# A change to a kernel

A Trainium2 kernel in raw Bass. Each change is traced through the code before it is run; then its result is given, and at the end why.

## The inputs

From the reference program:

~~~python
kernel_name = 'mk_gnn_ffn_d1_gnn_r16_8a17b1'
~~~

The reference program's inputs, by name, type and shape:

~~~text
x: float32 [6250, 256]
src: int32 [100000]
dst: int32 [100000]
L0_gnn_W_in: float32 [256, 256]
L0_gnn_b_in: float32 [256]
L0_gnn_Wl: float32 [4, 256, 256]
L0_gnn_bl: float32 [4, 256]
L0_gnn_Wg: float32 [4, 256, 256]
L0_gnn_bg: float32 [4, 256]
L0_gnn_gamma: float32 [4, 256]
L0_gnn_beta: float32 [4, 256]
L0_ffn_Wr: float32 [256, 8]
L0_ffn_br: float32 [8]
L0_ffn_W1: float32 [8, 256, 512]
L0_ffn_b1: float32 [8, 512]
L0_ffn_W2: float32 [8, 512, 256]
L0_ffn_b2: float32 [8, 256]
L0_ffn_gamma: float32 [256]
L0_ffn_beta: float32 [256]
~~~

## The kernel

This version passes the check below. Parts that the changes do not touch are left out, as marked.

~~~python
import concourse.bass as bass
from concourse import mybir
from contextlib import ExitStack
F32 = mybir.dt.float32
F16 = mybir.dt.float16
BF16 = mybir.dt.bfloat16
F8 = mybir.dt.float8e4
I32 = mybir.dt.int32
I16 = mybir.dt.int16
U32 = mybir.dt.uint32
U16 = mybir.dt.uint16
U8 = mybir.dt.uint8
ALU = mybir.AluOpType
ACT = mybir.ActivationFunctionType
AX = mybir.AxisListType.X
ds = bass.ds
P = 128
N = 6250
NE = 100000
D = 256
KC = D // P
T = -(-N // P)
LAST = N - (T - 1) * P
NB = -(-NE // P)
CH = -(-NB // P)
WIN = 18
STEP_LO, STEP_HI = 13, 17
SLOTS = STEP_HI + WIN
PAIRS = T // 2
COLS = -(-NB // WIN) * WIN
# ... lines 31 to 41 left out
RING = 3
LOOP = (T - 1) // RING
LAYERS = 4
SEVEN = 7
assert T % SEVEN == 0
EX, FF, TOP = 8, 512, 2
FC = FF // P
PADDST = (T + 1) * P - P // 2 + 8
EPS = 1e-5
SPAN = 30000.0
ROWNORM = 16.0
CAPACITY = float(-(-N * 5 // (4 * EX)))
# ... lines 54 to 59 stand in the diff
    eng.wait_ge(sem, value)
    eng.nop(nofuse=True)
class Steps:
    def __init__(self, eng, sem):
        self.eng, self.sem, self.base, self.k = eng, sem, 0, 0
    def at(self, base):
        self.base, self.k = base, 0
    def done(self, ins):
        ins.then_inc(self.sem, 1)
        self.k += 1
    def wait(self):
        self.eng.wait_ge(self.sem, self.base + self.k)
    def hold(self):
        hold(self.eng, self.sem, self.base + self.k)
def build(nc, x, src, dst, W_in, b_in, Wl, bl, Wg, bg, gamma, beta, Wr, br, W1, b1, W2, b2, fgamma, fbeta, out):
# ... lines 75 to 79 left out
    with ctx:
        def sb(name, shape, dt=F32):
            return ctx.enter_context(nc.sbuf_tensor(name, shape, dt))
        def sem(name):
            return ctx.enter_context(nc.semaphore(name))
        tab = sb("tab", [P, 2 * T, 2 * D], F16)
        tabf = tab[:, :, :].rearrange("p t f -> p (t f)").bitcast(F32)
        X = tabf[:, 0:T * D].rearrange("p (t f) -> p t f", f=D)
        H = tabf[:, T * D:].rearrange("p (t f) -> p t f", f=D)
# ... lines 89 to 94 left out
        at = [0]
        def part(region, words, size):
# ... lines 97 to 99 left out
        def scratch(words, place=None):
            return part(spare if place is None else place, words, T * D)
# ... lines 102 to 104 left out
        src_int = scratch(COLS).bitcast(I32)
        part_int = scratch(COLS).bitcast(I32)
        field = scratch(COLS).bitcast(I32)
        lane = scratch(COLS).bitcast(I32)
        block_max = scratch(CH)
        before = scratch(T)
        first = tabf[:, 0:T * D]
        at[0] = 0
# ... lines 113 to 124 stand in the diff
        startf = sb("startf", [1, T])
        stepf = sb("stepf", [1, PAIRS])
        steps = sb("steps", [1, PAIRS], I32)
        RW = 11136
        region = sb("region", [P, RW])
        at[0] = 0
# ... lines 131 to 137 left out
        at[0] = 0
# ... lines 139 to 142 left out
        LW = 2 * LAYERS * KC * D + 2 * D
# ... lines 144 to 147 left out
        bias = later[:, LW - D:LW]
        at[0] = 0
# ... lines 150 to 157 left out
        at[0] = 0
        Abuf = work((RING + 1) * T * P // 4)
        A_s = Abuf.bitcast(F8).rearrange("p (a m s) -> p a m s", m=T, s=P)
        A32_s = Abuf.bitcast(I32).rearrange("p (a w) -> p a w", a=RING + 1)
        AG_s = Abuf.bitcast(BF16).rearrange("p (a m s) -> p a m s", m=T, s=P)
        U = work(RING * D).rearrange("p (a f) -> p a f", f=D)
        uT = work(D).bitcast(F16).rearrange("p (a k n) -> p a k n", k=KC, n=P)
# ... lines 165 to 170 stand in the diff
        xb = work(RING * D).rearrange("p (a f) -> p a f", f=D)
        bg_s = region[:, RW - LAYERS * D:RW].rearrange("p (l f) -> p l f", f=D)
        assert at[0] <= RW and LAYERS * D == (RING + 1) * D
        Wsq = U[:, 0:KC, :]
        xnb = sb("xnb", [P, D])
        xnT = sb("xnT", [P, KC, P])
        iota = sb("iota", [P, P], F16)
        rep = sb("rep", [P, P, WIN], F16)
        iota_w = sb("iota_w", [P, W], I16)
        ident = sb("ident", [P, P])
        mean_w = sb("mean_w", [P, P])
        mean_last = sb("mean_last", [P, P])
        ones = sb("ones", [P, P])
# ... lines 184 to 186 left out
        group_base = sb("group_base", [P, FIELDS])
        valid = sb("valid", [P, T])
        eps_c = sb("eps_c", [P, 1])
# ... lines 190 to 198 stand in the diff
        root = sb("root", [P, T])
        dinv = sb("dinv", [P, T])
        gmax = sb("gmax", [P, 2 * LAYERS])
# ... lines 202 to 213 left out
        mv_all = sb("mv_all", [P, T, 2])
        rstd_all = sb("rstd_all", [P, T])
        st = sb("st", [P, 6])
        mv = sb("mv", [P, 2])
# ... lines 218 to 225 left out
        rs = sb("rs", [P, 1])
# ... lines 227 to 231 left out
        rscal = sb("rscal", [1, 3, 4])
        topi = sb("topi", [1, EX], U32)
        topw = sb("topw", [P, TOP])
        b1_s = sb("b1_s", [P, TOP, FC])
        fgam = sb("fgam", [P, D])
        fbet = sb("fbet", [P, D])
        bank = [ctx.enter_context(nc.psum_tensor(f"bank{i}", [P, 512], F32)) for i in range(8)]
        T3 = [bank[i][:, 0:D].rearrange("p (k n) -> p k n", k=KC) for i in range(8)]
# ... lines 240 to 293 left out
        a_in = [sem(f"a_in{a}") for a in range(RING + 1)]
# ... lines 295 to 314 left out
        x2_in = [sem(f"x2_in{u}") for u in range(RING)]
# ... lines 316 to 323 left out
        dve_route = sem("dve_route")
        exp_asked = sem("exp_asked")
        exp_done = sem("exp_done")
# ... lines 327 to 338 stand in the diff
        y_taken = sem("y_taken")
        dve_ffn = sem("dve_ffn")
        fvar_ready = sem("fvar_ready")
        pool_ffn = sem("pool_ffn")
        frstd_ready = sem("frstd_ready")
        out_ready = sem("out_ready")
        out_out = [sem(f"out_out{u}") for u in range(RING)]
# ... lines 346 to 349 left out
        CF = 8
        OUT_PER = [16 * (LOOP + 1), 16 * LOOP, 16 * LOOP]
        def spans(f):
            return f * PK, min(PK, T - f * PK)
        def tiles(eng, step, n0):
            step(n0, 0, 0, RING)
# ... lines 356 to 361 stand in the diff
                    step(i * RING + u, i, u, P)
            step(T - 1, LOOP, 0, LAST)
        def columns_all(step):
            step(0, 0, 0)
            for i in range(MLOOP):
                for k in range(1, 2 * MG + 1):
                    step(i * (2 * MG) + k, k, i)
# ... lines 369 to 380 left out
        def _(sp):
            full = (CH - 1) * P * P
            rest = (NE - full) // P
            for h in range(2):
                sp.sem_inc(a_written[h], 16)
            for u in range(RING):
                sp.sem_inc(out_out[u], 16)
            sp.sem_inc(g_written, 16 * PLANES)
# ... lines 389 to 396 left out
            sp.dma_start(bin_s[:], b_in.rearrange("(o f) -> o f", o=1).to_broadcast([P, D])).then_inc(wts_in, 16)
            for s, v in ((gam, gamma), (bet, beta), (blg, bl), (bg_s, bg)):
                for l in range(LAYERS):
                    sp.dma_start(s[:, l, :], v[l:l + 1, :].to_broadcast([P, D])).then_inc(wts_in, 16)
            sp.dma_start(Wr_s[:], Wr.rearrange("(k p) e -> p k e", p=P)).then_inc(wts_in, 16)
            sp.dma_start(br_s[:], br.rearrange("(o e) -> o e", o=1)).then_inc(wts_in, 16)
            sp.dma_start(fgam[:], fgamma.rearrange("(o f) -> o f", o=1).to_broadcast([P, D])).then_inc(wts_in, 16)
            sp.dma_start(fbet[:], fbeta.rearrange("(o f) -> o f", o=1).to_broadcast([P, D])).then_inc(wts_in, 16)
# ... lines 405 to 407 left out
            sp.dma_start(X[0:LAST, T - 1, :], x[(T - 1) * P:N, :]).then_inc(x_in, 16)
            def write(h, m0, width):
                sp.wait_ge(staged, m0 + width + 1)
                sp.dma_start(A[:, :, ds(m0, width), :].rearrange("t p m s -> p t (m s)"),
                             stage32[h][:, :, 0:width, :].rearrange("p t m s -> p t (m s)")).then_inc(a_written[h], 16)
# ... lines 413 to 421 left out
            def fast():
                layer_weights()
                def one(l, n0, last):
                    def load(n, t, i, a):
                        sp.wait_ge(agg_done, n + 1)
                        sp.dma_start(A32_s[:, a, :],
                                     A[ds(t, 1), :, :, :].rearrange("o p m s -> (o p) (m s)")).then_inc(a_in[a], 16)
# ... lines 429 to 451 left out
            with sp.Else():
                general()
            sp.wait_ge(top_ready, 1)
# ... lines 455 to 465 stand in the diff
            tiles3(sp, store)
            for u in range(RING):
                sp.wait_ge(out_out[u], OUT_PER[u] + 16)
        @block.gpsimd
        def _(pool):
            own = Steps(pool, pool_step)
# ... lines 472 to 474 left out
            pool.sem_inc(raw_set, 1)
# ... lines 476 to 479 left out
            pool.sem_inc(raw_set, 1)
            nc.gpsimd.affine_select(out=ident[:], in_=ident[:], compare_op=ALU.not_equal, fill=1.0, base=0,
                                    pattern=[[-1, P]], channel_multiplier=1).then_inc(const_set, 1)
            nc.gpsimd.affine_select(out=valid[:, T - 1:T], in_=valid[:, T - 1:T], compare_op=ALU.is_ge, fill=0.0,
                                    base=LAST - 1, pattern=[[0, 1]], channel_multiplier=-1).then_inc(const_set, 1)
# ... lines 485 to 493 left out
            nc.gpsimd.memset(ones[:], 1.0).then_inc(const_set, 1)
            nc.gpsimd.memset(one_b[:], 1.0).then_inc(const_set, 1)
            nc.gpsimd.memset(zero_b[:], 0.0).then_inc(const_set, 1)
            nc.gpsimd.memset(half_c[:], -0.5).then_inc(const_set, 1)
# ... lines 498 to 513 stand in the diff
            own = Steps(dve, dve_setup)
            def magnitude(to, of):
                own.done(v.scalar_tensor_tensor(out=to, in0=of, scalar=-1.0, in1=of, op0=ALU.mult, op1=ALU.max))
            dve.sem_inc(u_ready, RING)
            dve.sem_inc(x1_ready, RING)
            dve.sem_inc(g_masked, 1)
            dve.sem_inc(out_ready, SUP)
# ... lines 521 to 532 left out
            dve.sem_inc(before_set, 1)
# ... lines 534 to 580 left out
            def relative(m):
                start = dve.value_load(starts[0:1, m:m + 1], min_val=0, max_val=COLS - WIN)
                v.tensor_scalar(drel[m % 2][:], dstf[:, ds(start, WIN)], tile_base[:, m:m + 1], None,
                                ALU.subtract).then_inc(drel_ready, 1)
# ... lines 585 to 591 left out
            def hots(m, k, i):
                x_own.at(m * CX)
                if m % 2 == 0:
                    first_block[0] = dve.value_load(starts[0:1, m:m + 1], min_val=0,
                                                    max_val=COLS - (SLOTS if m < T - 1 else WIN))
# ... lines 597 to 599 left out
                for at, j in enumerate(slots):
                    if m > 1:
                        dve.wait_ge(hot_used, freed(m, j))
                    v.tensor_scalar(hot_s[:, j, :], iota_w[:, 0:WP], src_col[:, ds(first_block[0] + j, 1)],
                                    src_w[:, ds(first_block[0] + j, 1)], ALU.is_equal, ALU.mult).then_inc(hot_ready, 1)
# ... lines 605 to 729 left out
            v.reciprocal(wscale[:], wbound[:]).then_inc(wscale_set, 1)
# ... lines 731 to 739 left out
            dve.sem_inc(wx_ready, 1)
# ... lines 741 to 743 left out
            def moments(t):
# ... lines 745 to 750 left out
                v.tensor_copy(mv_all[:, t, :], mv2[:]).then_inc(var2_ready, 1)
            def normal(t):
# ... lines 753 to 759 left out
                add_rows(t, Zg).then_inc(xsum, 1)
            def one(l, n0, last):
# ... lines 762 to 767 left out
                def step(n, t, i, a):
                    tile_own.at(n * CT)
                    tile_own.done(v.tensor_tensor(hs, tab[:, here + t, 0:D], tab[:, here + t, D:2 * D], ALU.add))
                    dve.wait_ge(lo_ready, n + 1)
                    tile_own.done(v.tensor_tensor(acc_s, acc[a][:, 0:D], lo_f[:, a, :], ALU.add))
                    tile_own.wait()
                    tile_own.done(v.tensor_scalar(Q, acc_s, c_read[:, ds(t, 1)], None, ALU.mult))
                    tile_own.wait()
                    v.scalar_tensor_tensor(out=U[:, 0, :], in0=hs, scalar=c_own[:, ds(t, 1)], in1=Q, op0=ALU.mult,
                                           op1=ALU.add).then_inc(u_ready, 1)
                    late = last and a < RING
                    if late:
                        moments(t - 1)
                    dve.wait_ge(uT_copied, n + 2)
                    v.tensor_tensor(uT[:, 1, :, :], T3[3], uT[:, 0, :, :], ALU.subtract).then_inc(uT_split, 1)
                    if late:
                        normal(t - 1)
                    dve.wait_ge(mm_done, n + 1)
                    tile_own.done(v.scalar_tensor_tensor(out=Z, in0=bank[4][:, 0:D], scalar=c_back[:, ds(n, 1)],
                                                         in1=bias[:], op0=ALU.mult, op1=ALU.add))
                    tile_own.wait()
                    tile_own.done(v.tensor_scalar(Zn, Z, 0.0, None, ALU.max))
                    tile_own.hold()
                    tile_own.done(v.bn_stats(st[:], Zn))
                    tile_own.hold()
                    v.bn_aggr(mv[:], st[:]).then_inc(var_ready, 1)
                    dve.wait_ge(std_ready, n + 1)
                    tile_own.done(v.reciprocal(rs[:], sd[:]))
                    tile_own.wait()
                    tile_own.done(v.tensor_scalar(Z, Zn, mv[:, 0:1], rs[:], ALU.subtract, ALU.mult))
                    tile_own.wait()
                    tile_own.done(v.tensor_tensor(Zg, Z, gam[:, l, :], ALU.mult))
                    tile_own.wait()
                    assert tile_own.k == CT
                    v.tensor_tensor(hf, Zg, bet[:, l, :], ALU.add).then_inc(h_ready, 1)
                    dve.wait_ge(h_ready, n + 1)
                    if not last:
                        add_rows(t, hf)
                        low(n, there + t, hf, n + T, hi_ready)
                        return
                    u = (a + 1) % RING if a < RING else 0
                    dve.wait_ge(x2_in[u], 16 * (i + 2) if a == RING - 1 else 16 * (i + 1))
                    v.tensor_tensor(H[:, t, :], hf, xb[:, u, :], ALU.add).then_inc(x1_ready, 1)
# ... lines 811 to 814 left out
                if not last:
                    dve.wait_ge(tab_ready, (l + 2) * T)
                    dve.sem_inc(hsum_ready, 1)
            layers(dve, one)
# ... lines 819 to 824 stand in the diff
            own.wait()
            def softmax(a, b, width, k):
                own.done(v.reduce_max(rscal[:, k, 0:1], a, AX))
                own.wait()
                v.tensor_scalar(rscal[:, k, 1:2], rscal[:, k, 0:1], -1.0, None, ALU.mult).then_inc(exp_asked, 1)
                dve.wait_ge(exp_done, k + 1)
                own.done(v.reciprocal(rscal[:, k, 3:4], rscal[:, k, 2:3]))
# ... lines 832 to 837 left out
            own.done(v.reciprocal(sc, ld))
# ... lines 839 to 841 left out
            own.done(v.tensor_tensor(e2, rw, sw, ALU.mult))
            own.wait()
            softmax(e2, ex, EX, 1)
# ... lines 845 to 905 stand in the diff
            for s in (staged, words_ready, uT_copied, uT_split, g_words, g_staged):
                act.sem_inc(s, 1)
            def unpack(m, k, i):
# ... lines 909 to 920 left out
            def h0(t):
                hold(act, in_mm, t + 1)
                a.activation(X[:, t, :], bank[7][:, 0:D], ACT.Copy).then_inc(h0_ready, 1)
            def extract(m, k, i):
                act.wait_ge(xvar_ready, m + 1)
                a.activation(xsd[:], xmv[:, 1:2], ACT.Sqrt, bias=eps_c[:]).then_inc(xstd_ready, 1)
                if k:
                    act.wait_ge(xnT_done, m)
                    a.activation(xnT[:], T3[4], ACT.Copy).then_inc(xnT_copied, 1)
                    unpack(m - 1, k - 1, i)
                hold(act, xscale_ready, m + 1)
                a.activation(xnb[:], X[:, m, :], ACT.Identity, scale=xrs[:], bias=xnb_bias[:]).then_inc(xn_ready, 1)
# ... lines 933 to 942 left out
            a.activation(xnT[:], T3[4], ACT.Copy).then_inc(xnT_copied, 1)
            h0(T - 1)
            act.wait_ge(sqrt_asked, 1)
            a.activation(nstd[:], nmax[:, 0:1], ACT.Sqrt).then_inc(sqrt_done, 1)
# ... lines 947 to 966 left out
            a.activation(root[:], degp[:], ACT.Sqrt).then_inc(sqrt_done, 1)
            def high(n, to, h, at, asked, done):
                act.wait_ge(asked, n + 1)
                a.activation(tab[:, to, 0:D], h, ACT.Copy, scale=c_write[:, ds(at, 1)]).then_inc(done, 1)
# ... lines 971 to 973 left out
            with act.Fori(0, T // SEVEN) as i:
                for k in range(SEVEN):
                    t = i * SEVEN + k
                    a.activation(tab[:, T + t, 0:D], X[:, t, :], ACT.Copy, scale=c_write[:, ds(t, 1)]).then_inc(hi0_ready, 1)
            act.wait_ge(wscale_set, 1)
            for l in range(LAYERS):
                a.activation(Wx[:, 0, l, :, :], Wl_s[:, l, :, :], ACT.Copy, scale=wscale[:, l:l + 1]).then_inc(whi_done, 1)
            act.wait_ge(wx_ready, 1)
            def spread(t):
                act.wait_ge(var2_ready, t + 1)
                a.activation(sd2[:], mv_all[:, t, 1:2], ACT.Sqrt, bias=eps_c[:]).then_inc(std2_ready, 1)
            def one(l, n0, last):
                there = (l & 1) * T
                act.wait_ge(mean_done, l + 1)
                a.activation(mean_s, T3[5], ACT.Copy).then_inc(mean_copied, 1)
                def step(n, t, i, s):
                    act.wait_ge(agg_done, n + RING + 1)
                    a.activation(lo_f[:, s, :], acc[s][:, D:2 * D], ACT.Copy).then_inc(lo_ready, 1)
                    act.wait_ge(uT_done, n + 1)
                    a.activation(uT[:, 0, :, :], T3[3], ACT.Copy).then_inc(uT_copied, 1)
                    if last and s < RING:
                        spread(t - 1)
                    act.wait_ge(var_ready, n + 1)
                    a.activation(sd[:], mv[:, 1:2], ACT.Sqrt, bias=eps_c[:]).then_inc(std_ready, 1)
                    if not last:
                        high(n, there + t, hf, n + T, h_ready, hi_ready)
                tiles(act, step, n0)
# ... lines 1001 to 1030 stand in the diff
            pe.sem_inc(g_used, WIN)
            pe.sem_inc(agg_done, RING)
            pe.sem_inc(g_deg, 1)
            pe.sem_inc(plane_used, 1)
            pe.sem_inc(deg_done, MG + 1)
            pe.wait_ge(const_set, CONSTS)
            for s in range(2):
# ... lines 1038 to 1041 left out
                if s == 0:
                    pe.wait_ge(before_set, 1)
                    mm(bank[4][0:1, 0:T], ones[:, 0:1], before[:], start=True, stop=True).then_inc(starts_sum, 1)
# ... lines 1045 to 1075 left out
            def turn(t):
                pe.wait_ge(xn_ready, t + 1)
                for k in range(KC):
                    ins = nc.tensor.transpose(T3[4][:, k, :], xnb[:, k * P:(k + 1) * P], ident[:])
                ins.then_inc(xnT_done, 1)
# ... lines 1081 to 1104 left out
            mm(bank[4][:, 0:1], ones[:], bad[:], start=True, stop=True).then_inc(bad_sum, 1)
# ... lines 1106 to 1132 left out
            def turn_u(n):
                pe.wait_ge(u_ready, RING + n + 1)
# ... lines 1135 to 1146 left out
            def mean(l):
# ... lines 1148 to 1152 left out
                if l == 0:
                    pe.wait_ge(wmax_set, 1)
                    mm(bank[6][:, 0:LAYERS], ones[:], wbound[:], start=True, stop=True).then_inc(wsum_done, 1)
# ... lines 1156 to 1189 left out
            def general():
                def layer(l, here):
# ... lines 1192 to 1194 left out
                    def step(n, t, i, a):
                        pe.wait_ge(u_ready, n + 1)
                        for k in range(PLANES):
                            pe.wait_ge(plane_in, (n * PLANES + k + 1) * 16)
                            for m in range(T):
                                ins = mm(acc[a][:, :], AG_s[:, 0, m, :], tab[:, here + m, :],
                                         start=k == 0 and m == 0, stop=k == PLANES - 1 and m == T - 1)
                            ins.then_inc(plane_used, 1)
                        pe.wait_ge(plane_used, (n + 1) * PLANES + 1)
                        pe.sem_inc(agg_done, 1)
                        turn_u(n)
                        product_u(n, l)
                    tiles(pe, step, l * T)
                for l in range(LAYERS):
                    layer(l, (l + 1) % 2 * T)
            with pe.If(f == 0):
# ... lines 1211 to 1216 stand in the diff
            ins.then_inc(xmean_done, 1)
            pe.wait_ge(xmean_copied, 1)
            for k in range(KC):
                ins = mm(bank[5][0:1, 0:EX], mcol[:, k:k + 1], Wr_s[:, k, :], start=k == 0, stop=k == KC - 1)
# ... lines 1221 to 1270 stand in the diff
        "L0_ffn_gamma", "L0_ffn_beta"]
def kernel(**inputs):
    import numpy as np
# ... lines 1274 to 1285 left out
~~~

## The check

Each version is built for the chip and then run in the instruction-level simulator with its race detector on. The run must end, and the outputs must be finite and agree with the reference within bounds. A version can fail by a data race, a semaphore race, a deadlock, NaN or inf, wrong values, a read of memory that it has not written, or a refusal by the build. The simulator fills memory that was never written with NaN and refuses most reads of bytes that still belong to an earlier tile.

## Change 1, to the kernel above

~~~diff
--- before.py
+++ after.py
@@ -54,6 +54,10 @@
 DIV = -(-2048 // LANES)
 CONSTS = 12
 SUP = RING
+GR = LOOP + 1
+ZSCALE = 1024.0
+TINY = 1e-15
+SCAN = 512
 TURN_AT, PRODUCT_AT = 0, 8
 BEFORE_T, BEFORE_MM = 14, 24
 def hold(eng, sem, value):
@@ -113,12 +117,15 @@
         W1_s = scratch(TOP * KC * FF, first).rearrange("p (k f) -> p k f", f=FF)
         W2_s = scratch(TOP * FC * D, first).rearrange("p (a c f) -> p a c f", a=TOP, c=FC)
         SUPW = SUP * P
-        gT = scratch(TOP * FC * SUPW, first).rearrange("p (f n) -> p f n", f=TOP * FC)
-        xfT = scratch(KC * SUPW, first).rearrange("p (k n) -> p k n", k=KC)
+        W1x = scratch(TOP * KC * FF, first).bitcast(F16).rearrange("p (a k f) -> p a k f", a=2, f=FF)
+        W2x = scratch(TOP * FC * D, first).bitcast(F16).rearrange("p (b a c f) -> p b a c f", b=2, a=TOP, c=FC)
+        xfT = scratch(2 * KC * SUPW, first).bitcast(F16).rearrange("p (b a k n) -> p b a k n", b=2, a=2, k=KC)
+        xf_s = scratch(2 * SUP * D, first).rearrange("p (u f) -> p u f", f=D)
         b2_s = scratch(TOP * D, first).rearrange("p (a f) -> p a f", a=TOP)
         b2c = scratch(D, first)
         dstf = sb("dstf", [P, COLS])
         srcf = sb("srcf", [P, COLS])
+        scan_s = [dstf[:, 0:SCAN], srcf[:, 0:SCAN]]
         src_col = sb("src_col", [P, COLS])
         src_w = sb("src_w", [P, COLS])
         starts = sb("starts", [1, T], I32)
@@ -165,6 +172,9 @@
         at[0] += (RING + 1) * D
         Wl_s = region[:, at[0]:at[0] + LAYERS * KC * D].rearrange("p (l k f) -> p l k f", l=LAYERS, k=KC)
         at[0] -= (RING + 1) * D
+        gT = region[:, at[0]:at[0] + RING * SUPW].rearrange("p (b n) -> p b n", n=SUPW)
+        gx = Abuf[:, 0:2 * TOP * FC * SUPW].bitcast(F16).rearrange("p (b a f n) -> p b a f n", b=2, a=2, n=SUPW)
+        assert RING * SUPW <= (RING + 4) * D
         lo_f = work((RING + 1) * D).rearrange("p (a f) -> p a f", f=D)
         acc_s, hs, Q, Z, Zn, Zg, hf = (work(D) for _ in range(7))
         mean_s = work(D).rearrange("p (k n) -> p k n", k=KC)
@@ -190,9 +200,19 @@
         half_c = sb("half_c", [P, 1])
         Win_s = sb("Win_s", [P, KC, D])
         bin_s = sb("bin_s", [P, D])
-        blg = sb("blg", [P, LAYERS, D])
-        gam = sb("gam", [P, LAYERS, D])
-        bet = sb("bet", [P, LAYERS, D])
+        layer_rows = sb("layer_rows", [P, 3 * LAYERS, D])
+        blg, gam, bet = (layer_rows[:, k * LAYERS:(k + 1) * LAYERS, :] for k in range(3))
+        xfb = layer_rows[:, 0:3 * SUP, :]
+        e_lim = sb("e_lim", [P, 3 * EX])
+        e_root = sb("e_root", [P, 3 * EX])
+        e_bound = sb("e_bound", [P, 2 * EX])
+        e_tab = sb("e_tab", [P, 5, EX])
+        e_sel = sb("e_sel", [P, TOP, 5])
+        e_reach = sb("e_reach", [P, TOP])
+        e_most = sb("e_most", [P, 2])
+        g_scale = sb("g_scale", [P, TOP])
+        y_scale = sb("y_scale", [P, 1])
+        idle_gelu = sb("idle_gelu", [1, 1])
         bad = sb("bad", [P, 1])
         flag = sb("flag", [1, 1], I32)
         degp = sb("degp", [P, T])
@@ -327,12 +347,28 @@
         top_ready = sem("top_ready")
         w_ready = sem("w_ready")
         w_spread = sem("w_spread")
-        w1_in = sem("w1_in")
+        scan_in = [sem(f"scan_in{b}") for b in range(2)]
+        scan_done = sem("scan_done")
+        lim_set = sem("lim_set")
+        lim_sum = sem("lim_sum")
+        lim_root = sem("lim_root")
+        sel_ready = sem("sel_ready")
+        g_scale_set = sem("g_scale_set")
+        w1_in = [sem(f"w1_in{a}") for a in range(TOP)]
+        b2_in = sem("b2_in")
         w2_in = sem("w2_in")
+        w1_high = sem("w1_high")
+        w1_split = sem("w1_split")
+        w2_high = sem("w2_high")
+        w2_split = sem("w2_split")
         ew_ready = sem("ew_ready")
         xf_ready = sem("xf_ready")
         xfT_done = sem("xfT_done")
         xfT_copied = sem("xfT_copied")
+        xfT_split = sem("xfT_split")
+        pre_done = sem("pre_done")
+        g_high = sem("g_high")
+        g_split = sem("g_split")
         up_done = sem("up_done")
         gelu_done = sem("gelu_done")
         down_done = sem("down_done")
@@ -356,6 +392,10 @@
             with eng.Fori(0, LOOP) as i:
                 for a in range(RING):
                     step(n0 + (i * RING + a + 1), i * RING + a + 1, i, a)
+        def rows(t):
+            return P if t < T - 1 else LAST
+        def in_group(i):
+            return min(SUP, T - i * SUP) if 0 <= i < GR else 0
         def tiles3(eng, step):
             with eng.Fori(0, LOOP) as i:
                 for u in range(RING):
@@ -455,11 +495,12 @@
             chosen = [sp.value_load(topi[0:1, a:a + 1], min_val=0, max_val=EX - 1) for a in range(TOP)]
             for a, e in enumerate(chosen):
                 sp.dma_start(W1_s[:, a * KC:(a + 1) * KC, :],
-                             W1[ds(e, 1), :, :].rearrange("o (k p) f -> p (o k) f", p=P)).then_inc(w1_in, 16)
-                sp.dma_start(b1_s[:, a, :], b1[ds(e, 1), :].rearrange("o (p c) -> (o p) c", c=FC)).then_inc(w1_in, 16)
+                             W1[ds(e, 1), :, :].rearrange("o (k p) f -> p (o k) f", p=P)).then_inc(w1_in[a], 16)
+                sp.dma_start(b1_s[:, a, :], b1[ds(e, 1), :].rearrange("o (p c) -> (o p) c", c=FC)).then_inc(w1_in[a], 16)
+            for a, e in enumerate(chosen):
+                sp.dma_start(b2_s[:, a, :], b2[ds(e, 1), :].to_broadcast([P, D])).then_inc(b2_in, 16)
             for a, e in enumerate(chosen):
                 sp.dma_start(W2_s[:, a, :, :], W2[ds(e, 1), :, :].rearrange("o (p c) f -> p (o c) f", c=FC)).then_inc(w2_in, 16)
-                sp.dma_start(b2_s[:, a, :], b2[ds(e, 1), :].to_broadcast([P, D])).then_inc(w2_in, 16)
             def store(t, i, u, r):
                 sp.wait_ge(out_ready, t + SUP + 1)
                 sp.dma_start(out[ds(t * P, r), :], xb[0:r, u, :]).then_inc(out_out[u], 16)
@@ -498,16 +539,77 @@
             nc.gpsimd.iota(rep[:], pattern=[[1, P], [0, WIN]], base=0, channel_multiplier=0,
                            allow_small_or_imprecise_dtypes=True).then_inc(const_set, 1)
             pool.wait_ge(tab_ready, T)
+            width = SCAN // EX
+            pieces = [w.rearrange("e (p c) f -> p e (c f)", p=P)[:, :, c * width:(c + 1) * width]
+                      for w in (W1, W2) for c in range(D * FF // P // width)]
+            each = len(pieces) // 2
+            def fetch(c):
+                if c > 1:
+                    pool.wait_ge(scan_done, c - 1)
+                if c < len(pieces):
+                    nc.gpsimd.dma_start(scan_s[c % 2].rearrange("p (e c) -> p e c", e=EX),
+                                        pieces[c]).then_inc(scan_in[c % 2], 16)
+                else:
+                    nc.gpsimd.dma_start(scan_s[c % 2][:, 0:EX * FC].rearrange("p (e c) -> p e c", c=FC),
+                                        b1.rearrange("e (p c) -> p e c", c=FC)).then_inc(scan_in[c % 2], 16)
+            def square(x):
+                own.done(nc.gpsimd.tensor_tensor(x, x, x, ALU.mult))
+                own.hold()
+            def total(sums, width, to):
+                while width > 1:
+                    width //= 2
+                    own.hold()
+                    own.done(nc.gpsimd.tensor_tensor(to if width == 1 else sums[:, :, 0:width], sums[:, :, 0:width],
+                                                     sums[:, :, width:2 * width], ALU.add))
+            sums = [w[:, 0:SCAN].rearrange("p (e c) -> p e c", e=EX) for w in (src_col, src_w)]
+            for m in sums:
+                own.done(nc.gpsimd.memset(m, 0.0))
+            own.wait()
+            fetch(0)
+            for c in range(len(pieces)):
+                fetch(c + 1)
+                m = sums[c // each]
+                hold(pool, scan_in[c % 2], (c // 2 + 1) * 16)
+                square(scan_s[c % 2])
+                if c:
+                    pool.wait_ge(scan_done, c)
+                nc.gpsimd.tensor_tensor(m, m, scan_s[c % 2].rearrange("p (e c) -> p e c", e=EX),
+                                        ALU.add).then_inc(scan_done, 1)
+            hold(pool, scan_done, len(pieces))
+            hold(pool, scan_in[0], (len(pieces) // 2 + 1) * 16)
+            for k, m in enumerate(sums):
+                total(m, width, e_lim[:, k * EX:(k + 1) * EX].unsqueeze(2))
+            square(scan_s[0][:, 0:EX * FC])
+            total(scan_s[0][:, 0:EX * FC].rearrange("p (e c) -> p e c", c=FC), FC, e_lim[:, 2 * EX:].unsqueeze(2))
+            own.wait()
+            pool.sem_inc(lim_set, 1)
             def again(t, i, u, r):
                 hold(pool, x1_ready, t + 1)
                 nc.gpsimd.dma_start(xb[0:r, u, :], x[ds(t * P, r), :]).then_inc(x2_in[u], 16)
             tiles3(pool, again)
-            def rsqrt(t, i, u, r):
+            def rsqrt(t):
+                r = rows(t)
                 hold(pool, fvar_ready, t + 1)
                 nc.gpsimd.tensor_scalar(sd[0:r, :], mv[0:r, 1:2], EPS, 1.0, ALU.add, ALU.mult).then_inc(pool_ffn, 1)
                 hold(pool, pool_ffn, t + 1)
                 nc.gpsimd.tensor_tensor(rs[0:r, :], sd[0:r, :], half_c[0:r, :], ALU.pow).then_inc(frstd_ready, 1)
-            tiles3(pool, rsqrt)
+            def residuals(t):
+                r = rows(t)
+                if t >= 3 * SUP:
+                    pool.wait_ge(y_taken, t - 3 * SUP + 1)
+                hold(pool, xf_ready, t + 1)
+                nc.gpsimd.tensor_tensor(xfb[0:r, t % (3 * SUP), :], xf_s[0:r, t % (2 * SUP), :], b2c[0:r, :],
+                                        ALU.add).then_inc(pre_done, 1)
+                nc.gpsimd.tensor_tensor(H[0:r, t, :], H[0:r, t, :], fbet[0:r, :], ALU.add).then_inc(pre_done, 1)
+            hold(pool, ew_ready, 1)
+            for t in range(2 * SUP):
+                residuals(t)
+            for i in range(GR + 1):
+                for u in range(SUP):
+                    if 0 <= (i - 1) * SUP + u < T:
+                        rsqrt((i - 1) * SUP + u)
+                    if (i + 2) * SUP + u < T:
+                        residuals((i + 2) * SUP + u)
         @block.vector
         def _(dve):
             v = nc.vector
@@ -819,6 +921,19 @@
             dve.wait_ge(xsum, T)
             dve.sem_inc(hsum_ready, 1)
             own = Steps(dve, dve_route)
+            dve.wait_ge(lim_root, 1)
+            own.done(v.tensor_scalar(e_bound[:], e_root[:, 0:2 * EX], TINY, None, ALU.max))
+            own.wait()
+            own.done(v.tensor_copy(e_tab[:, 4, :], e_bound[:, EX:2 * EX]))
+            own.done(v.scalar_tensor_tensor(out=e_tab[:, 3, :], in0=e_bound[:, 0:EX], scalar=ROWNORM,
+                                            in1=e_root[:, 2 * EX:3 * EX], op0=ALU.mult, op1=ALU.add))
+            own.done(v.tensor_scalar(e_tab[:, 2, :], e_bound[:, 0:EX], 1.0 / (SPAN * ZSCALE), None, ALU.mult))
+            own.wait()
+            own.done(v.tensor_tensor(e_tab[:, 3, :], e_tab[:, 3, :], e_tab[:, 4, :], ALU.mult))
+            own.done(v.tensor_scalar(e_bound[:], e_bound[:], 1.0 / SPAN, None, ALU.mult))
+            own.wait()
+            own.done(v.reciprocal(e_tab[:, 0:2, :].rearrange("p a e -> p (a e)"), e_bound[:]))
+            own.wait()
             dve.wait_ge(logits_done, 1)
             lg, ex, rw, ld, sc, sw, e2, t8 = (ra[:, k, :] for k in range(8))
             own.done(v.tensor_tensor(lg, bank[5][0:1, 0:EX], br_s[:], ALU.add))
@@ -845,61 +960,128 @@
             own.done(v.max(t8, ex))
             own.wait()
             v.max_index(topi[:], t8, ex).then_inc(top_ready, 1)
+            def choose(a):
+                e = dve.value_load(topi[0:1, a:a + 1], min_val=0, max_val=EX - 1)
+                v.tensor_copy(e_sel[:, a, :].unsqueeze(2), e_tab[:, :, ds(e, 1)]).then_inc(sel_ready, 1)
+            def xf(t):
+                r = rows(t)
+                if t >= 2 * SUP:
+                    dve.wait_ge(xfT_done, t - 2 * SUP + 1)
+                    dve.wait_ge(pre_done, 2 * (t - 2 * SUP) + 1)
+                v.tensor_scalar(xf_s[0:r, t % (2 * SUP), :], H[0:r, t, :], mv_all[0:r, t, 0:1], rstd_all[0:r, t:t + 1],
+                                ALU.subtract, ALU.mult).then_inc(xf_ready, 1)
+            def xf_low(t):
+                i, u, r = t // SUP, t % SUP, rows(t)
+                dve.wait_ge(xfT_copied, t + 1)
+                v.scalar_tensor_tensor(out=xfT[:, i % 2, 1, :, u * P:u * P + r], in0=T3[3 + u % 2][:, :, 0:r],
+                                       scalar=ZSCALE, in1=xfT[:, i % 2, 0, :, u * P:u * P + r], op0=ALU.mult,
+                                       op1=ALU.subtract).then_inc(xfT_split, 1)
+            for u in range(SUP):
+                xf(u)
             softmax(t8[:, 0:TOP], ra[:, 9, 0:TOP], TOP, 2)
             dve.sem_inc(w_ready, 1)
+            dve.wait_ge(top_ready, 1)
+            for a in range(TOP):
+                choose(a)
+            for u in range(SUP):
+                xf_low(u)
             dve.wait_ge(w_spread, 1)
             own.done(v.tensor_copy(topw[:], bank[5][:, 0:TOP]))
             own.wait()
-            route_own, own = own, Steps(dve, dve_ffn)
-            def xf(t, u, r):
-                v.tensor_scalar(U[0:r, u, :], H[0:r, t, :], mv_all[0:r, t, 0:1], rstd_all[0:r, ds(t, 1)], ALU.subtract,
-                                ALU.mult).then_inc(xf_ready, 1)
-            def result(t, i, u, r):
-                own.at(t * CF)
-                own.done(v.tensor_scalar(Zn[0:r], H[0:r, t, :], mv_all[0:r, t, 0:1], rstd_all[0:r, ds(t, 1)],
-                                         ALU.subtract, ALU.mult))
+            dve.wait_ge(sel_ready, TOP)
+            own.done(v.tensor_tensor(e_reach[:], e_sel[:, :, 3], topw[:], ALU.mult))
+            own.wait()
+            own.done(v.reduce_max(e_most[:, 0:1], e_reach[:], AX))
+            own.wait()
+            own.done(v.tensor_scalar(e_most[:, 1:2], e_most[:, 0:1], 1.0 / SPAN, None, ALU.mult))
+            own.done(v.tensor_scalar(y_scale[:], e_most[:, 0:1], 1.0 / SPAN, 1.0 / SPAN, ALU.mult, ALU.mult))
+            own.wait()
+            own.done(v.reciprocal(e_most[:, 0:1], e_most[:, 1:2]))
+            own.wait()
+            v.scalar_tensor_tensor(out=g_scale[:], in0=topw[:], scalar=e_most[:, 0:1], in1=e_sel[:, :, 4], op0=ALU.mult,
+                                   op1=ALU.mult).then_inc(g_scale_set, 1)
+            dve.wait_ge(g_scale_set, 1)
+            def w1_low(a):
+                for k in range(a * KC, (a + 1) * KC):
+                    dve.wait_ge(w1_high, k + 1)
+                    v.scalar_tensor_tensor(out=W1x[:, 1, k, :], in0=W1_s[:, k, :], scalar=e_sel[:, a, 0:1],
+                                           in1=W1x[:, 0, k, :], op0=ALU.mult, op1=ALU.subtract).then_inc(w1_split, 1)
+            def w2_low(a):
+                dve.wait_ge(w2_high, a + 1)
+                v.scalar_tensor_tensor(out=W2x[:, 1, a, :, :], in0=W2_s[:, a, :, :], scalar=e_sel[:, a, 1:2],
+                                       in1=W2x[:, 0, a, :, :], op0=ALU.mult, op1=ALU.subtract).then_inc(w2_split, 1)
+            def g_low(i, f):
+                q, w = i * TOP * FC + f, in_group(i) * P if in_group(i) == SUP else LAST
+                dve.wait_ge(g_high, q + 1)
+                v.scalar_tensor_tensor(out=gx[:, i % 2, 1, f, 0:w], in0=gT[:, q % RING, 0:w],
+                                       scalar=g_scale[:, f // FC:f // FC + 1], in1=gx[:, i % 2, 0, f, 0:w], op0=ALU.mult,
+                                       op1=ALU.subtract).then_inc(g_split, 1)
+            def gathered(t):
+                u, r = t % SUP, rows(t)
                 dve.wait_ge(down_done, t + 1)
-                own.done(v.tensor_tensor(Z[0:r], bank[5 + u][0:r, 0:D], b2c[0:r, :], ALU.add))
-                own.wait()
-                own.done(v.tensor_tensor(Zg[0:r], Z[0:r], Zn[0:r], ALU.add))
-                own.hold()
+                dve.wait_ge(pre_done, 2 * t + 1)
+                v.scalar_tensor_tensor(out=Zg[0:r], in0=bank[5 + u][0:r, 0:D], scalar=y_scale[0:r, :],
+                                       in1=xfb[0:r, t % (3 * SUP), :], op0=ALU.mult, op1=ALU.add).then_inc(y_taken, 1)
+                hold(dve, y_taken, t + 1)
                 own.done(v.bn_stats(st[0:r, :], Zg[0:r]))
                 own.hold()
                 v.bn_aggr(mv[0:r, :], st[0:r, :]).then_inc(fvar_ready, 1)
+            def result(t):
+                i, u, r = t // SUP, t % SUP, rows(t)
+                dve.wait_ge(fvar_ready, t + 1)
+                own.done(v.scalar_tensor_tensor(out=Z[0:r], in0=Zg[0:r], scalar=mv[0:r, 0:1], in1=fgam[0:r, :],
+                                                      op0=ALU.subtract, op1=ALU.mult))
+                own.wait()
                 dve.wait_ge(frstd_ready, t + 1)
-                own.done(v.tensor_scalar(Z[0:r], Zg[0:r], mv[0:r, 0:1], rs[0:r, :], ALU.subtract, ALU.mult))
-                own.wait()
-                own.done(v.tensor_tensor(Zn[0:r], Z[0:r], fgam[0:r, :], ALU.mult))
-                own.wait()
-                own.done(v.tensor_tensor(Zg[0:r], Zn[0:r], fbet[0:r, :], ALU.add))
-                own.wait()
-                assert own.k == CF - 1
+                dve.wait_ge(pre_done, 2 * t + 2)
                 dve.wait_ge(out_out[u], (i + 1) * 16)
-                own.done(v.tensor_tensor(xb[0:r, u, :], Zg[0:r], H[0:r, t, :], ALU.add))
-                own.wait()
-                dve.sem_inc(out_ready, 1)
+                v.scalar_tensor_tensor(out=xb[0:r, u, :], in0=Z[0:r], scalar=rs[0:r, :], in1=H[0:r, t, :], op0=ALU.mult,
+                                       op1=ALU.add).then_inc(out_ready, 1)
+            w1_low(0)
             for u in range(SUP):
-                xf(u, u, P)
-            dve.wait_ge(w2_in, 16 * 2 * TOP)
-            for a in range(TOP):
-                route_own.done(v.tensor_scalar(W2_s[:, a, :, :], W2_s[:, a, :, :], topw[:, a:a + 1], None, ALU.mult))
-            route_own.done(v.tensor_scalar(b2c[:], b2_s[:, 0, :], topw[:, 0:1], None, ALU.mult))
-            route_own.wait()
-            route_own.done(v.scalar_tensor_tensor(out=b2c[:], in0=b2_s[:, 1, :], scalar=topw[:, 1:2], in1=b2c[:],
-                                            op0=ALU.mult, op1=ALU.add))
-            route_own.wait()
-            dve.sem_inc(ew_ready, 1)
-            with dve.Fori(0, LOOP - 1) as i:
-                for u in range(SUP):
-                    dve.wait_ge(xfT_done, i * SUP + u + 1)
-                    xf((i + 1) * SUP + u, u, P)
-                for u in range(SUP):
-                    result(i * SUP + u, i, u, P)
-            dve.wait_ge(xfT_done, T - SUP)
-            xf(T - 1, 0, LAST)
-            for u in range(SUP):
-                result(T - 1 - SUP + u, LOOP - 1, u, P)
-            result(T - 1, LOOP, 0, LAST)
+                xf(SUP + u)
+            w1_low(1)
+            dve.wait_ge(b2_in, 16 * TOP)
+            own.done(v.tensor_scalar(b2c[:], b2_s[:, 0, :], topw[:, 0:1], None, ALU.mult))
+            own.wait()
+            v.scalar_tensor_tensor(out=b2c[:], in0=b2_s[:, 1, :], scalar=topw[:, 1:2], in1=b2c[:],
+                                   op0=ALU.mult, op1=ALU.add).then_inc(ew_ready, 1)
+            def ffn(i):
+                def mine(f):
+                    if i < GR:
+                        g_low(i, f)
+                def before(u, step):
+                    if u < in_group(i - 1):
+                        step((i - 1) * SUP + u)
+                def after(u):
+                    if u < in_group(i + 1):
+                        xf_low((i + 1) * SUP + u)
+                    if u < in_group(i + 2):
+                        xf((i + 2) * SUP + u)
+                mine(0)
+                mine(1)
+                if in_group(i - 2) == SUP:
+                    gathered((i - 1) * SUP - 1)
+                mine(2)
+                if in_group(i - 2) == SUP:
+                    result((i - 1) * SUP - 1)
+                before(0, gathered)
+                after(0)
+                mine(3)
+                before(0, result)
+                mine(4)
+                mine(5)
+                before(1, gathered)
+                after(1)
+                mine(6)
+                before(1, result)
+                mine(7)
+                after(2)
+                if i == 0:
+                    for a in range(TOP):
+                        w2_low(a)
+            for i in range(GR + 1):
+                ffn(i)
         @block.scalar
         def _(act):
             a = nc.scalar
@@ -1001,30 +1183,53 @@
                 if last:
                     spread(T - 1)
             layers(act, one)
+            act.wait_ge(lim_sum, 1)
+            a.activation(e_root[:], bank[6][:, 0:3 * EX], ACT.Sqrt).then_inc(lim_root, 1)
             act.wait_ge(xmean_done, 1)
             a.activation(mcol[:], bank[5][:, 0:KC], ACT.Copy).then_inc(xmean_copied, 1)
             for k, (row, width) in enumerate(((0, EX), (6, EX), (7, TOP))):
                 act.wait_ge(exp_asked, k + 1)
                 a.activation(ra[:, 8, 0:width], ra[:, row, 0:width], ACT.Exp, bias=rscal[:, k, 1:2],
                              accum_out=rscal[:, k, 2:3]).then_inc(exp_done, 1)
-            def xfT_tile(t, u, r):
+            a.activation(idle_gelu[:], rscal[:, 0, 0:1], ACT.Gelu)
+            def xf_high(t):
+                i, u, r = t // SUP, t % SUP, rows(t)
                 act.wait_ge(xfT_done, t + 1)
-                a.activation(xfT[:, :, u * P:u * P + r], T3[3 + u % 2][:, :, 0:r], ACT.Copy).then_inc(xfT_copied, 1)
-            def gelus(g0, w):
+                a.activation(xfT[:, i % 2, 0, :, u * P:u * P + r], T3[3 + u % 2][:, :, 0:r], ACT.Copy,
+                             scale=ZSCALE).then_inc(xfT_copied, 1)
+            def w1_high_part(e):
+                act.wait_ge(sel_ready, e + 1)
+                act.wait_ge(w1_in[e], 32)
+                for k in range(e * KC, (e + 1) * KC):
+                    a.activation(W1x[:, 0, k, :], W1_s[:, k, :], ACT.Copy, scale=e_sel[:, e, 0:1]).then_inc(w1_high, 1)
+            def w2_high_part(e):
+                act.wait_ge(w2_in, 16 * TOP)
+                a.activation(W2x[:, 0, e, :, :], W2_s[:, e, :, :], ACT.Copy, scale=e_sel[:, e, 1:2]).then_inc(w2_high, 1)
+            def gelu(i, f):
+                q, e, w = i * TOP * FC + f, f // FC, in_group(i) * P if in_group(i) == SUP else LAST
+                act.wait_ge(up_done, q + 1)
+                if q >= RING:
+                    act.wait_ge(g_split, q - RING + 1)
+                a.activation(gT[:, q % RING, 0:w], bank[q % RING][:, 0:w], ACT.Gelu, bias=b1_s[:, e, f % FC:f % FC + 1],
+                             scale=e_sel[:, e, 2:3]).then_inc(gelu_done, 1)
+                if f == 0 and i > 1:
+                    act.wait_ge(down_done, (i - 1) * SUP)
+                act.wait_ge(g_scale_set, 1)
+                act.wait_ge(gelu_done, q + 1)
+                a.activation(gx[:, i % 2, 0, f, 0:w], gT[:, q % RING, 0:w], ACT.Copy,
+                             scale=g_scale[:, e:e + 1]).then_inc(g_high, 1)
+            for u in range(SUP):
+                xf_high(u)
+            for e in range(TOP):
+                w1_high_part(e)
+            for i in range(GR):
                 for f in range(TOP * FC):
-                    act.wait_ge(up_done, g0 + f + 1)
-                    a.activation(gT[:, f, 0:w], bank[f % 3][:, 0:w], ACT.Gelu,
-                                 bias=b1_s[:, f // FC, f % FC:f % FC + 1]).then_inc(gelu_done, 1)
-            for u in range(SUP):
-                xfT_tile(u, u, P)
-            act.wait_ge(w1_in, 16 * 2 * TOP)
-            with act.Fori(0, LOOP - 1) as i:
-                gelus(i * (TOP * FC), SUP * P)
-                for u in range(SUP):
-                    xfT_tile((i + 1) * SUP + u, u, P)
-            gelus((LOOP - 1) * TOP * FC, SUP * P)
-            xfT_tile(T - 1, 0, LAST)
-            gelus(LOOP * TOP * FC, LAST)
+                    gelu(i, f)
+                    if f in (2, 5, 7) and f // 3 < in_group(i + 1):
+                        xf_high((i + 1) * SUP + f // 3)
+                if i == 0:
+                    for e in range(TOP):
+                        w2_high_part(e)
         @block.tensor
         def _(pe):
             mm = nc.tensor.matmul
@@ -1211,6 +1416,8 @@
                 fast()
             with pe.Else():
                 general()
+            pe.wait_ge(lim_set, 1)
+            mm(bank[6][:, 0:3 * EX], ones[:], e_lim[:], start=True, stop=True).then_inc(lim_sum, 1)
             pe.wait_ge(hsum_ready, LAYERS + 1)
             for k in range(KC):
                 ins = mm(bank[5][:, k:k + 1], hsum[:, k * P:(k + 1) * P], mean_w[:, 0:1], start=True, stop=True)
@@ -1221,50 +1428,58 @@
             ins.then_inc(logits_done, 1)
             pe.wait_ge(w_ready, 1)
             mm(bank[5][:, 0:TOP], ones[0:1, :], ra[:, 9, 0:TOP], start=True, stop=True).then_inc(w_spread, 1)
-            def turn(t, u, r):
+            SPLIT = ((0, 0), (0, 1), (1, 0))
+            def turn(t):
+                u, r = t % SUP, rows(t)
                 pe.wait_ge(xf_ready, t + 1)
-                if u >= 2:
-                    pe.wait_ge(xfT_copied, t - 1)
+                if t > 1:
+                    pe.wait_ge(xfT_split, t - 2 if u == 1 else t - 1 if u == 2 else t)
                 for k in range(KC):
-                    ins = nc.tensor.transpose(T3[3 + u % 2][:, k, 0:r], U[0:r, u, k * P:(k + 1) * P], ident[0:r, 0:r])
+                    ins = nc.tensor.transpose(T3[3 + u % 2][:, k, 0:r], xf_s[0:r, t % (2 * SUP), k * P:(k + 1) * P],
+                                              ident[0:r, 0:r])
                 ins.then_inc(xfT_done, 1)
-            def up(s, g0, ntile, w):
-                pe.wait_ge(xfT_copied, ntile)
+            def up(i, f):
+                q, w = i * TOP * FC + f, in_group(i) * P if in_group(i) == SUP else LAST
+                if f == 0:
+                    pe.wait_ge(xfT_split, i * SUP + in_group(i))
+                if i == 0 and f % FC == 0:
+                    pe.wait_ge(w1_split, (f // FC + 1) * KC)
+                if q >= RING:
+                    pe.wait_ge(gelu_done, q - RING + 1)
+                n = 0
+                for b, c in SPLIT:
+                    for k in range(KC):
+                        ins = mm(bank[q % RING][:, 0:w], W1x[:, b, f // FC * KC + k, f % FC:FF:FC], xfT[:, i % 2, c, k, 0:w],
+                                 start=n == 0, stop=n == 3 * KC - 1)
+                        n += 1
+                ins.then_inc(up_done, 1)
+            def down(t):
+                i, u, r = t // SUP, t % SUP, rows(t)
+                pe.wait_ge(g_split, (i + 1) * TOP * FC)
+                if i == 0:
+                    pe.wait_ge(w2_split, TOP)
+                else:
+                    pe.wait_ge(y_taken, t - SUP + 1)
+                n = 0
                 for f in range(TOP * FC):
-                    if f >= 3:
-                        pe.wait_ge(gelu_done, g0 + f - 2)
-                    for k in range(KC):
-                        ins = mm(bank[f % 3][:, 0:w], W1_s[:, f // FC * KC + k, f % FC:FF:FC], xfT[:, k, 0:w],
-                                 start=k == 0, stop=k == KC - 1)
-                    ins.then_inc(up_done, 1)
-            def down(g0, u, r):
-                for f in range(TOP * FC):
-                    ins = mm(bank[5 + u][0:r, 0:D], gT[:, f, u * P:u * P + r], W2_s[:, f // FC, f % FC, :],
-                             start=f == 0, stop=f == TOP * FC - 1)
+                    for b, c in SPLIT:
+                        ins = mm(bank[5 + u][0:r, 0:D], gx[:, i % 2, b, f, u * P:u * P + r], W2x[:, c, f // FC, f % FC, :],
+                                 start=n == 0, stop=n == 3 * TOP * FC - 1)
+                        n += 1
                 ins.then_inc(down_done, 1)
-            F8 = TOP * FC
             for u in range(SUP):
-                turn(u, u, P)
-            pe.wait_ge(w1_in, 16 * 2 * TOP)
-            with pe.Fori(0, LOOP - 1) as i:
-                up(i, i * F8, (i + 1) * SUP, SUP * P)
-                for u in range(SUP):
-                    turn((i + 1) * SUP + u, u, P)
-                pe.wait_ge(gelu_done, (i + 1) * F8)
-                pe.wait_ge(ew_ready, 1)
-                for u in range(SUP):
-                    pe.wait_ge(out_ready, (i + 1) * SUP)
-                    down(i * F8, u, P)
-            up(LOOP - 1, (LOOP - 1) * F8, T - 1, SUP * P)
-            turn(T - 1, 0, LAST)
-            pe.wait_ge(gelu_done, LOOP * F8)
-            for u in range(SUP):
-                pe.wait_ge(out_ready, T - 1)
-                down((LOOP - 1) * F8, u, P)
-            up(LOOP, LOOP * F8, T, LAST)
-            pe.wait_ge(gelu_done, (LOOP + 1) * F8)
-            pe.wait_ge(out_ready, T)
-            down(LOOP * F8, 0, LAST)
+                turn(u)
+            for i in range(GR + 1):
+                for u, part in enumerate(((0, 1, 2), (3, 4, 5), (6, 7))):
+                    if i < GR:
+                        for f in part:
+                            up(i, f)
+                    if u == SUP - 1 and u < in_group(i + 1):
+                        turn((i + 1) * SUP + u)
+                    if u < in_group(i - 1):
+                        down((i - 1) * SUP + u)
+                    if u < SUP - 1 and u < in_group(i + 1):
+                        turn((i + 1) * SUP + u)
 WTS = 16 * (2 + 4 * LAYERS + 4)
 _INS = ["x", "src", "dst", "L0_gnn_W_in", "L0_gnn_b_in", "L0_gnn_Wl", "L0_gnn_bl", "L0_gnn_Wg", "L0_gnn_bg",
         "L0_gnn_gamma", "L0_gnn_beta", "L0_ffn_Wr", "L0_ffn_br", "L0_ffn_W1", "L0_ffn_b1", "L0_ffn_W2", "L0_ffn_b2",
~~~

### Trace

1. Hunks in order.
 - Constants: GR=17, ZSCALE, TINY, SCAN=512.
 - X-half scratch: W1x, W2x, xfT (hi/lo, two groups) and xf_s (6 slots). scan_s lies over dstf and srcf.
 - Region: gT ring of 3 at the old Wl_s place; gx over Abuf.
 - layer_rows merges blg, gam and bet; xfb takes its first 9 rows. Small e_* tiles are added.
 - New semaphores; helpers rows and in_group.
 - SP: w1_in per expert, b2_in, w2_in.
 - Pool: weight scan, lim_set, rsqrt, residuals.
 - DVE: bound table, choose, splits, gathered, result.
 - ACT: e_root, xf_high, the high halves, gelu.
 - PE: lim matmul, turn, up, down, fully unrolled.

2. Sizes. T=49, LAST=106, LOOP=16. The `first` part holds 2048·4 (W1_s, W2_s, W1x, W2x) + 1536 + 1536 + 512 + 256 = 12032 words, under T*D = 12544. xfT is 3072 halves = 2·2·2·384. gx takes 6144 words of Abuf's 4·49·128/4 = 6272. gT is 1152 words and starts where lo_f (1024) starts, so it spills 128 words into acc_s; Z, Zn and Zg lie past 1792 and are untouched. The new small tiles come to about 0.5 KB; the SBUF total depends on left-out lines and cannot be formed.

3. Are the reused bytes dead? xfb is first written by Pool after `hold(pool, ew_ready, 1)`, which follows the last layer's DVE reads of gam and bet. gx and gT are first written by ACT after up_done, and those matmuls follow every A_s matmul in PE order and, through xf_ready, the last DVE use of lo_f. The scan writes dstf and srcf after `pool.wait_ge(tab_ready, T)`; the first table scales by c_write, derived from degrees, which come after the hots. Those lines are partly left out; what is printed is consistent with it.

4. Scan counts. 256·512/128 = 1024 per expert, width 64, so 16 pieces per matrix and 32 in all. fetch(c) waits scan_done >= c-1, meaning piece c-2, the previous user of that buffer, is consumed. Piece 31 waits scan_in[1] >= 256, which is its sixteenth load. b1 goes to buffer 0 as load 17, and the code waits (16+1)·16. Only one DMA per scan_in semaphore is in flight, which meets the Trainium skill's DMA page, where two DMAs sharing a semaphore can pass a wait early. square holds before the add, and the add waits scan_done >= c before touching m again. total halves 64 to 1 with a hold each time; its last output is [P,8,1]. `own.wait()` precedes lim_set.

5. Bounds chain. PE waits lim_set and writes bank 6; ACT takes e_root; DVE waits lim_root. Pool reaches lim_set before `again` and needs only tab_ready, so there is no cycle. In e_tab, row 4 is copied before row 3 multiplies it, with waits; e_bound is rescaled after its readers are waited on. e_most column 0 is inverted only after y_scale has read it and `own.wait()`.

6. Algebra. Up: W1·SPAN/b1w times xf·1024, undone by e_sel column 2 = b1w/(SPAN·1024). Down: g·topw·b2w·SPAN/most times W2·SPAN/b2w, undone by most/SPAN². Entries are at most the Frobenius norm, so they stay within 30000; xf has row norm at most 16, giving 16384. All of this fits fp16. Typical W1 values are 30000/362, about 83, so the low halves keep enough bits. The output is (Zg-mean)·gamma·rs + (H+beta), with Zg = y + xf + b2c, which equals the old formula.

7. First trips on banks 3 and 4. Tile 2 waits split 1 (tile 0, bank 3); tile 3 (u=0) waits 3, covering tile 2; tile 4 (u=1) waits 2, covering tile 1; tile 5 waits 4, covering tile 3. All correct. ACT reads the bank first and DVE only after xfT_copied, so no two engines share it.

8. Could group 0 deadlock? PE does up 0..2, then turn(3), with xf(3) issued ahead. ACT does gelu 0..2, then xf_high(3). DVE does mine 0..2, then xf_low(3), then xf(6), which waits pre_done >= 1; Pool supplies that after ew_ready, already signalled. gelu(3) needs g_split 1, satisfied. turn(4) follows up(5), xf_high(4) follows gelu(5), xf_low(4) follows mine(5). turn(5) waits split 4, xf_high(5) follows gelu(7). Then w2_high_part and w2_low match. No wait points forward.

9. Middle trip. Group 1: up q=8 waits split 6 and gelu_done 6. down(0) waits g_split 8 and w2_split 2, both produced in ffn(0). gathered(0) follows mine(2), as PE issues down(0) after up(1,2). turn(8) stands before down(2), so DVE's after(2) can finish ffn(1), and gathered(2) falls in ffn(2). gelu(2,0) waits down_done 3, which PE reaches before up(2,0). down(5) waits y_taken 3, from gathered(2), early in ffn(2).

10. Pool against DVE. Pool order is rsqrt(0), residuals(9), rsqrt(1), residuals(10), rsqrt(2), residuals(11). residuals(9) needs xf(9), which DVE issues after gathered(0) and before result(0), and y_taken 1. xf(9) needs pre_done 7, given by residuals(3). result(0) needs frstd_ready 1, already free to come. Does rsqrt(2) stalling until ffn(2) block DVE? xf(11) needs only pre_done 11, so no.

11. Single buffers mv, sd, rs, Zg. Each gathered(t+1) is issued after result(t). Pool's write of rs for t+1 waits fvar_ready t+2, signalled behind result(t)'s read; the skill's tensor-engine page calls the VectorE queue strict FIFO, and bn_aggr is also held behind bn_stats. Zg's last read is waited on by own.wait in result. xfb slot reuse waits y_taken t-8.

12. Double buffers. xf_high for group i+1 follows up_done of group i, so up(i-1) has left that xfT half. gx half i%2 is rewritten after down_done (i-1)·3, covering groups up to i-2; g_low follows g_high. gT slot q%3 waits g_split q-2, and bank q%3 waits gelu_done q-2.

13. Last trips. in_group(16)=1, so w=106. turn(48) runs in PE i=15, xf(48) in ffn(14), xf_low(48) in ffn(15). up(16,0) waits 49. In i=17, down(48) waits g_split 136 and y_taken 46; DVE does tile 47, then 48; Pool's i=17 does rsqrt(48). The store's count t+SUP+1 matches out_ready's start of 3.

14. Operand legality: choose copies [P,5,1] to [P,5,1]; matmuls take fp16 on both sides into fp32 PSUM, moving width 384 at most; Pool touches only SBUF; every DVE instruction has at most one PSUM tensor.

15. No printed line fails. The riskiest new access is Pool's scan over dstf, srcf, src_col and src_w, guarded by `pool.wait_ge(tab_ready, T)`, whose producers are partly left out; next comes the unseen SBUF total. The forecast is a pass.

Verdict before the run: it passes the check (chance of passing: 82 in 100).

### Result

The version passed the check. It also gave the right result on a Trainium2 chip.

## Why change 1 passed

A near version deadlocked:

~~~text
DeadlockException: Deadlock detected!
simulate(): machine quiescent with 22 timeline(s) still parked — deadlock:
  core 0 I-13305: parked on SemWait { wait: SyncWait { sync_type: semaphore, id: 207, ant_name: Some("w1_high"), wait_mode: sem_ge_imm, wait_value: Some(1), wait_reg: None }, receive_overhead_ns: 7 }
  core 0 I-16718: parked on SemWait { wait: SyncWait { sync_type: semaphore, id: 213, ant_name: Some("xfT_done"), wait_mode: sem_ge_imm, wait_value: Some(3), wait_reg: None }, receive_overhead_ns: 8 }
[cut]
~~~

From that version to this one (the hunks that bear on the fault; one other is left out):

~~~diff
--- before.py
+++ after.py
@@ -971,4 +971,10 @@
                 v.tensor_scalar(xf_s[0:r, t % (2 * SUP), :], H[0:r, t, :], mv_all[0:r, t, 0:1], rstd_all[0:r, t:t + 1],
                                 ALU.subtract, ALU.mult).then_inc(xf_ready, 1)
+            def xf_low(t):
+                i, u, r = t // SUP, t % SUP, rows(t)
+                dve.wait_ge(xfT_copied, t + 1)
+                v.scalar_tensor_tensor(out=xfT[:, i % 2, 1, :, u * P:u * P + r], in0=T3[3 + u % 2][:, :, 0:r],
+                                       scalar=ZSCALE, in1=xfT[:, i % 2, 0, :, u * P:u * P + r], op0=ALU.mult,
+                                       op1=ALU.subtract).then_inc(xfT_split, 1)
             for u in range(SUP):
                 xf(u)
@@ -978,4 +984,6 @@
             for a in range(TOP):
                 choose(a)
+            for u in range(SUP):
+                xf_low(u)
             dve.wait_ge(w_spread, 1)
             own.done(v.tensor_copy(topw[:], bank[5][:, 0:TOP]))
@@ -1003,10 +1011,4 @@
                 v.scalar_tensor_tensor(out=W2x[:, 1, a, :, :], in0=W2_s[:, a, :, :], scalar=e_sel[:, a, 1:2],
                                        in1=W2x[:, 0, a, :, :], op0=ALU.mult, op1=ALU.subtract).then_inc(w2_split, 1)
-            def xf_low(t):
-                i, u, r = t // SUP, t % SUP, rows(t)
-                dve.wait_ge(xfT_copied, t + 1)
-                v.scalar_tensor_tensor(out=xfT[:, i % 2, 1, :, u * P:u * P + r], in0=T3[3 + u % 2][:, :, 0:r],
-                                       scalar=ZSCALE, in1=xfT[:, i % 2, 0, :, u * P:u * P + r], op0=ALU.mult,
-                                       op1=ALU.subtract).then_inc(xfT_split, 1)
             def g_low(i, f):
                 q, w = i * TOP * FC + f, in_group(i) * P if in_group(i) == SUP else LAST
@@ -1036,8 +1038,5 @@
                 v.scalar_tensor_tensor(out=xb[0:r, u, :], in0=Z[0:r], scalar=rs[0:r, :], in1=H[0:r, t, :], op0=ALU.mult,
                                        op1=ALU.add).then_inc(out_ready, 1)
-            route_own = own
             w1_low(0)
-            for u in range(SUP):
-                xf_low(u)
             for u in range(SUP):
                 xf(SUP + u)
~~~

The easiest place to break was start-up, over PSUM banks 3 and 4. Tile 2 reuses tile 0's bank, so PE's `turn(2)` waits `xfT_split` >= 1. Only DVE's `xf_low(0)` gives that.

In the near version DVE issued `w1_low(0)` before `xf_low`. The waits closed a ring:
- DVE stood at `dve.wait_ge(w1_high, k + 1)`.
- ACT signals `w1_high` only in `w1_high_part`, queued behind `xf_high(2)`, which waits `xfT_done` >= 3.
- PE raises `xfT_done` to 3 only in `turn(2)`, which waits for DVE.

The message shows the first two sides: `w1_high` wait_value 1 (I-13305) and `xfT_done` wait_value 3 (I-16718). PE's side is likely among the cut lines.

This version runs `for u in range(SUP): xf_low(u)` straight after `choose(a)`, ahead of `dve.wait_ge(w_spread, 1)` and `w1_low(0)`. `xf_low(0)` needs only `xf_high(0)`, which needs `turn(0)`, and `turn(0)` waits no split. PE reaches the turns because `dve.sem_inc(w_ready, 1)` comes earlier. The split then rises, and tile 2 and the weight halves follow.

The rule comes from the code: each engine's stream stops at an unmet wait, so a signal queued behind that wait cannot satisfy it.

The trace in hindsight. The forecast was right, but no step closed the start-up ring. Step 7 recounts "Tile 2 waits split 1" correctly, yet does not place `xf_low(0)` before `w1_low(0)`. Step 8 begins at group 0's `up`, `gelu` and `mine` and says "No wait points forward" without that prologue.

Step 14 is false: "matmuls take fp16 on both sides" fails for the new `ones[:]` by `e_lim[:]` matmul, which is F32 on both.

Step 5 is false at "e_most column 0 is inverted": the reciprocal reads column 1 and writes column 0; the order it claims holds.

Step 1 is false at "gT ring of 3 at the old Wl_s place": `gT` is cut after `at[0] -= (RING + 1) * D`, so it starts where `lo_f` starts, 1024 words before `Wl_s`, as step 2 says.

The other recounts stand, among them 12032 words, 32 pieces, `g_split` 136 and `y_taken` 46. Steps 2, 3 and 15 rested on left-out lines for the SBUF total and the scan buffers' last readers; for this version the passing build settles the first, and the passing run the second on the branches that it took.

To carry over. When a PSUM bank's release moves to a second engine's split instruction, trace the prologue of all three engines from the first bank reuse, and check that the releasing instruction is not queued behind a wait on work that follows that reuse.
